# A change to a kernel

A Trainium2 kernel in Tile for eight cores. Each change is traced through the code before it is run; then its result is given, and at the end why.

## The inputs

From the reference program:

~~~python
kernel_name = 'mk_adaln_d1_jaxref_r4_ba4b26'
~~~

The reference program's inputs, by name, type and shape, before any split over the cores:

~~~text
L0_attn_inputs: bfloat16 [8, 1024, 256]
L0_attn_w_in: bfloat16 [768, 256]
L0_attn_w_out: bfloat16 [256, 256]
L0_attn_b_out: bfloat16 [256]
L0_ffn_W_r: bfloat16 [256, 256]
L0_ffn_W_k: bfloat16 [256, 256]
L0_ffn_W_v: bfloat16 [256, 256]
L0_ffn_mu_r: bfloat16 [256]
L0_ffn_mu_k: bfloat16 [256]
L0_c: bfloat16 [8, 256]
L0_wmod: bfloat16 [256, 1536]
~~~

## The kernel

This version passes the check below.

~~~python
import concourse.bass as bass
import concourse.tile as tile
from concourse import mybir
from concourse.libnrt import ArmIdentity, get_dma_mask_from_physical, logical_to_physical_core_id
BF = mybir.dt.bfloat16
F32 = mybir.dt.float32
ALU = mybir.AluOpType
ACT = mybir.ActivationFunctionType
AX = ("core_a", "core_b", "hbm")
NB = 8
H, HD = 16, 16
EPS = 1e-5
def input_shard_spec():
    return {"L0_attn_inputs": (AX, None, None), "L0_c": (AX, None)}
def _target(arm):
    base = arm.logical - arm.logical % 8
    phys = logical_to_physical_core_id(base)
    return phys, ArmIdentity(phys, n=128).pa
def kernel(tc, ins, outs):
    nc = tc.nc
    x_d, w_in_d, w_out_d, b_out_d = (ins[k] for k in ("L0_attn_inputs", "L0_attn_w_in", "L0_attn_w_out", "L0_attn_b_out"))
    wr_d, wk_d, wv_d = ins["L0_ffn_W_r"], ins["L0_ffn_W_k"], ins["L0_ffn_W_v"]
    mur_d, muk_d, c_d, wmod_d = ins["L0_ffn_mu_r"], ins["L0_ffn_mu_k"], ins["L0_c"], ins["L0_wmod"]
    out_d = outs[0]
    RING = 2
    LAG = 4
    import contextlib
    with contextlib.ExitStack() as st:
        cst = st.enter_context(tc.sbuf_pool(name="cst", bufs=1))
        wk = st.enter_context(tc.sbuf_pool(name="wk", bufs=3))
        pp = st.enter_context(tc.sbuf_pool(name="pp", bufs=LAG + 3))
        ps_s = st.enter_context(tc.psum_pool(name="ps_s", bufs=RING))
        ps_a = st.enter_context(tc.psum_pool(name="ps_a", bufs=1))
        ps_m = st.enter_context(tc.psum_pool(name="ps_m", bufs=7 - 2 * RING))
        st.enter_context(tc.manual_schedule())
        xs = cst.tile([128, NB, 256], BF, name="xs")
        xv = x_d[0, :, :].rearrange("(b p) d -> p b d", p=128)
        win = cst.tile([128, 6, 256], BF, name="win")
        wiv = w_in_d[:, :].rearrange("(k p) d -> p k d", p=128)
        wmod = cst.tile([128, 2, 1536], BF, name="wmod")
        wmv = wmod_d[:, :].rearrange("(k p) e -> p k e", p=128)
        ccol = cst.tile([128, 2], BF, name="ccol")
        bcol = cst.tile([128, 2], BF, name="bcol")
        mur = cst.tile([128, 2], BF, name="mur")
        muk = cst.tile([128, 2], BF, name="muk")
        wout = cst.tile([128, 2, 256], BF, name="wout")
        wr = cst.tile([128, 2, 256], BF, name="wr")
        wkk = cst.tile([128, 2, 256], BF, name="wkk")
        wv = cst.tile([128, 2, 256], BF, name="wv")
        nc.sync.dma_start(out=ccol[:], in_=c_d[0, :].rearrange("(k p) -> p k", p=128))
        nc.sync.dma_start(out=xs[:, 0:2, :], in_=xv[:, 0:2, :])
        nc.scalar.dma_start(out=win[:, 0:4, :], in_=wiv[:, 0:4, :])
        nc.sync.dma_start(out=wmod[:, :, 0:512], in_=wmv[:, :, 0:512])
        nc.scalar.dma_start(out=win[:, 4:6, :], in_=wiv[:, 4:6, :])
        nc.sync.dma_start(out=xs[:, 2:4, :], in_=xv[:, 2:4, :])
        nc.sync.dma_start(out=wmod[:, :, 512:1536], in_=wmv[:, :, 512:1536])
        for t, d in ((bcol, b_out_d), (mur, mur_d), (muk, muk_d)):
            nc.sync.dma_start(out=t[:], in_=d[:].rearrange("(k p) -> p k", p=128))
        for t, d in ((wout, w_out_d), (wr, wr_d), (wkk, wk_d), (wv, wv_d)):
            nc.sync.dma_start(out=t[:], in_=d[:, :].rearrange("(k p) d -> p k d", p=128))
        nc.sync.dma_start(out=xs[:, 4:8, :], in_=xv[:, 4:8, :])
        onesb = cst.tile([128, 512], BF, name="onesb")
        nc.vector.memset(onesb[:], 1.0)
        ident = cst.tile([128, 128], BF, name="ident")
        nc.gpsimd.affine_select(out=ident[:], in_=onesb[:, 0:128], compare_op=ALU.is_equal, fill=0.0, base=0,
                                pattern=[[-1, 128]], channel_multiplier=1)
        neghalf = cst.tile([128, 4], F32, name="neghalf")
        nc.gpsimd.memset(neghalf[:], -0.5)
        hm4 = cst.tile([128, 4, 2], F32, name="hm4")
        nc.gpsimd.memset(hm4[:], 0.25)
        nc.gpsimd.affine_select(out=hm4[:], in_=hm4[:], compare_op=ALU.is_ge, fill=0.0, base=0,
                                pattern=[[-16, 4], [-64, 2]], channel_multiplier=1)
        nc.gpsimd.affine_select(out=hm4[:], in_=hm4[:], compare_op=ALU.is_ge, fill=0.0, base=15,
                                pattern=[[16, 4], [64, 2]], channel_multiplier=-1)
        hm = cst.tile([128, 4], F32, name="hm")
        nc.vector.tensor_reduce(out=hm[:], in_=hm4[:], op=ALU.max, axis=mybir.AxisListType.X)
        KT = cst.tile([128, 2, 1024], BF, name="KT")
        QM = cst.tile([128, NB, 2, 4, 128], BF, name="QM")
        V = cst.tile([128, NB, H, HD + 1], BF, name="V")
        h2T = cst.tile([128, 2, 1026], BF, name="h2T")
        xb = cst.tile([128, NB, 256], BF, name="xb")
        y = cst.tile([128, NB, 256], BF, name="y")
        rec = cst.tile([128, NB, H], F32, name="rec")
        recv = cst.tile([128, 8, NB, 256], BF, name="recv")
        wu = ps_s.tile([128, 512], F32, name="wu", tag="S")
        for _ in range(9):
            nc.tensor.matmul(wu[:], lhsT=onesb[:, 0:128], rhs=onesb[:], start=True, stop=True)
        th = cst.tile([128, 2], F32, name="th")
        nc.scalar.activation(out=th[:], in_=ccol[:], func=ACT.Tanh, scale=0.5)
        ch = cst.tile([128, 2], F32, name="ch")
        nc.vector.tensor_scalar(out=ch[:], in0=ccol[:], scalar1=0.5, scalar2=None, op0=ALU.mult)
        silf = cst.tile([128, 2], F32, name="silf")
        nc.vector.scalar_tensor_tensor(out=silf[:], in0=th[:], scalar=1.0, in1=ch[:], op0=ALU.add, op1=ALU.mult)
        sil = cst.tile([128, 2, 2], BF, name="sil")
        nc.vector.tensor_copy(out=sil[:, :, 0], in_=silf[:])
        nc.vector.tensor_tensor(out=sil[:, :, 1], in0=silf[:], in1=sil[:, :, 0], op=ALU.subtract)
        def mod_cols(lo, hi):
            pm = ps_m.tile([128, hi - lo], F32, name="pmod", tag="m")
            for m in range(lo, hi):
                for k in range(2):
                    for s in range(2):
                        nc.tensor.matmul(pm[:, m - lo:m - lo + 1], lhsT=wmod[:, k, m * 128:(m + 1) * 128],
                                         rhs=sil[:, k, s:s + 1], start=(k + s == 0), stop=(k + s == 2))
            return pm
        modT = cst.tile([128, 12], F32, name="modT")
        winT = cst.tile([128, 2, 768], BF, name="winT")
        def ln_stats(src, name):
            st6 = wk.tile([128, 6], F32, name=name + "st", tag=name + "st")
            nc.vector.bn_stats(out=st6[:], in_=src)
            mv = wk.tile([128, 2], F32, name=name + "mv", tag=name + "mv")
            nc.vector.bn_aggr(out=mv[:], in_=st6[:])
            ve = wk.tile([128, 1], F32, name=name + "ve", tag=name + "ve")
            nc.vector.tensor_scalar(out=ve[:], in0=mv[:, 1:2], scalar1=EPS, scalar2=None, op0=ALU.add)
            rs = wk.tile([128, 1], F32, name=name + "rs", tag=name + "rs")
            nc.gpsimd.tensor_tensor(out=rs[:], in0=ve[:], in1=neghalf[:, 0:1], op=ALU.pow)
            return mv, rs
        def ln_apply(src, mv, rs, name):
            xn = wk.tile([128, 256], BF, name=name + "xn", tag=name + "xn")
            nc.vector.tensor_scalar(out=xn[:], in0=src, scalar1=mv[:, 0:1], scalar2=rs[:], op0=ALU.subtract, op1=ALU.mult)
            return xn
        def to_T(xn, dst, sc, bi, name):
            pt = ps_m.tile([128, 2, 128], BF, name=name, tag="m")
            for k in range(2):
                nc.tensor.transpose(pt[:, k, :], xn[:, k * 128:(k + 1) * 128], ident[:])
            for k in range(2):
                nc.vector.tensor_scalar(out=dst(k), in0=pt[:, k, :], scalar1=sc[:, k:k + 1], scalar2=bi[:, k:k + 1],
                                        op0=ALU.mult, op1=ALU.add)
        def prep(i, stats=None):
            if stats is None:
                stats = ln_stats(xs[:, i, :], "l1")
                yield 3
            xn = ln_apply(xs[:, i, :], *stats, "l1")
            yield
            hT = wk.tile([128, 2, 128], BF, name="hT", tag="hT")
            to_T(xn, lambda k: hT[:, k, :], modT[:, 2:4], modT[:, 0:2], "phT")
            yield
            pk = ps_m.tile([128, 2, 2, 128], F32, name="pqk", tag="m")
            for s in range(2):
                for g in range(2):
                    for k in range(2):
                        nc.tensor.matmul(pk[:, s, g, :], lhsT=winT[:, k, s * 256 + g * 128:s * 256 + (g + 1) * 128], rhs=hT[:, k, :],
                                         start=(k == 0), stop=(k == 1))
            qT = wk.tile([128, 2, 128], BF, name="qT", tag="qT")
            nc.vector.tensor_copy(out=qT[:], in_=pk[:, 0, :, :])
            nc.vector.tensor_copy(out=KT[:, :, i * 128:(i + 1) * 128], in_=pk[:, 1, :, :])
            for e in range(4):
                nc.vector.tensor_scalar(out=QM[:, i, :, e, :], in0=qT[:], scalar1=hm[:, e:e + 1], scalar2=None, op0=ALU.mult)
            yield
            pv = ps_m.tile([128, 256], F32, name="pv", tag="m")
            for k in range(2):
                nc.tensor.matmul(pv[:], lhsT=hT[:, k, :], rhs=winT[:, k, 512:768], start=(k == 0), stop=(k == 1))
            nc.vector.tensor_copy(out=V[:, i, :, 0:HD], in_=pv[:].rearrange("p (h d) -> p h d", h=H))
            yield
        W = {}
        gates = cst.tile([128, 4], F32, name="gates")
        mus = cst.tile([128, 8], F32, name="mus")
        bbc = cst.tile([128, 256], BF, name="bbc")
        def weights2():
            pm = mod_cols(4, 12)
            nc.vector.tensor_copy(out=modT[:, 4:12], in_=pm[:])
            yield
            nc.vector.tensor_scalar(out=modT[:, 8:10], in0=modT[:, 8:10], scalar1=1.0, scalar2=None, op0=ALU.add)
            sgs, abs_ = [], []
            for o, m, f in ((0, 4, 1.0), (2, 10, 0.5)):
                sg = cst.tile([128, 2], F32, name=f"sg{o}")
                nc.vector.tensor_scalar(out=sg[:], in0=modT[:, m:m + 2], scalar1=0.0, scalar2=2.0 * f, op0=ALU.is_ge, op1=ALU.mult)
                ab = cst.tile([128, 2], F32, name=f"ab{o}")
                nc.vector.tensor_scalar(out=ab[:], in0=modT[:, m:m + 2], scalar1=-1.0, scalar2=0.25, op0=ALU.mult, op1=ALU.max)
                sgs.append(sg), abs_.append(ab)
            for o, m, f in ((0, 4, 1.0), (2, 10, 0.5)):
                nc.vector.tensor_tensor(out=abs_[o // 2][:], in0=modT[:, m:m + 2], in1=abs_[o // 2][:], op=ALU.max)
            for o, m in ((0, mur), (4, muk)):
                nc.vector.tensor_copy(out=mus[:, o:o + 2], in_=m[:])
                nc.vector.tensor_scalar(out=mus[:, o + 2:o + 4], in0=m[:], scalar1=-1.0, scalar2=1.0, op0=ALU.mult, op1=ALU.add)
            for o, m, f in ((0, 4, 1.0), (2, 10, 0.5)):
                nc.vector.scalar_tensor_tensor(out=gates[:, o:o + 2], in0=sgs[o // 2][:], scalar=-f, in1=abs_[o // 2][:], op0=ALU.add, op1=ALU.mult)
            yield
            bg = cst.tile([128, 2], F32, name="bg")
            nc.vector.tensor_tensor(out=bg[:], in0=bcol[:], in1=gates[:, 0:2], op=ALU.mult)
            bls = []
            for k in range(2):
                bl = cst.tile([128, 128], BF, name=f"bl{k}")
                nc.vector.tensor_scalar(out=bl[:], in0=onesb[:, 0:128], scalar1=bg[:, k:k + 1], scalar2=None, op0=ALU.mult)
                bls.append(bl)
            yield
            pb = ps_m.tile([128, 256], F32, name="pb", tag="m")
            for k in range(2):
                nc.tensor.matmul(pb[:, k * 128:(k + 1) * 128], lhsT=bls[k][:], rhs=ident[:], start=True, stop=True)
            nc.vector.tensor_copy(out=bbc[:], in_=pb[:])
            yield
            def tr(src, name):
                pt = ps_m.tile([128, 2, 256], BF, name=name, tag="m")
                for k in range(2):
                    for e in range(2):
                        nc.tensor.transpose(pt[:, k, e * 128:(e + 1) * 128], src[:, e, k * 128:(k + 1) * 128], ident[:])
                return pt
            for src, o, name in ((wout, 0, "woT"), (wv, 2, "wvT")):
                g = cst.tile([128, 2, 256], BF, name=name + "g")
                for e in range(2):
                    nc.vector.tensor_scalar(out=g[:, e, :], in0=src[:, e, :], scalar1=gates[:, o + e:o + e + 1], scalar2=None, op0=ALU.mult)
                yield
                pt = tr(g, name + "p")
                t = cst.tile([128, 2, 256], BF, name=name)
                nc.vector.tensor_copy(out=t[:], in_=pt[:])
                W[name] = t
                yield
            for src, o, name in ((wkk, 4, "wkT"), (wr, 0, "wrT")):
                pt = tr(src, name + "p")
                W[name] = [cst.tile([128, 2, 256], BF, name=f"{name}{s}") for s in range(2)]
                for s in range(2):
                    for k in range(2):
                        nc.vector.tensor_scalar(out=W[name][s][:, k, :], in0=pt[:, k, :], scalar1=mus[:, o + 2 * s + k:o + 2 * s + k + 1], scalar2=None, op0=ALU.mult)
                yield
        A = {}
        def normalise(i, acc):
            nc.vector.reciprocal(out=rec[:, i, :], in_=acc[:, :, HD])
            A[i] = cst.tile([128, H, HD], BF, name=f"A{i}")
            nc.vector.tensor_tensor(out=A[i][:], in0=acc[:, :, 0:HD], in1=rec[:, i, :].unsqueeze(2).to_broadcast([128, H, HD]), op=ALU.mult)
        def post(i):
            pt = ps_m.tile([128, 2, 128], BF, name="paT", tag="m")
            Af = A[i][:].rearrange("p h d -> p (h d)")
            for k in range(2):
                nc.tensor.transpose(pt[:, k, :], Af[:, k * 128:(k + 1) * 128], ident[:])
            aT = wk.tile([128, 2, 128], BF, name="aT", tag="aT")
            nc.vector.tensor_copy(out=aT[:], in_=pt[:])
            nc.gpsimd.tensor_tensor(out=xb[:, i, :], in0=xs[:, i, :], in1=bbc[:], op=ALU.add)
            yield
            po = ps_m.tile([128, 256], F32, name="po", tag="m")
            for k in range(2):
                nc.tensor.matmul(po[:], lhsT=aT[:, k, :], rhs=W["woT"][:, k, :], start=(k == 0), stop=(k == 1))
            x1 = wk.tile([128, 256], BF, name="x1", tag="x1")
            nc.vector.tensor_tensor(out=x1[:], in0=po[:], in1=xb[:, i, :], op=ALU.add)
            stats = ln_stats(x1[:], "l2")
            yield 3
            xn = ln_apply(x1[:], *stats, "l2")
            yield
            o = 2 + i * 128
            to_T(xn, lambda k: h2T[:, k, o:o + 128], modT[:, 8:10], modT[:, 6:8], "ph2T")
            yield
            pk = ps_m.tile([128, 2, 128], F32, name="pfk", tag="m")
            for d in range(2):
                n = 0
                for s in range(2):
                    for k in range(2):
                        nc.tensor.matmul(pk[:, d, :], lhsT=W["wkT"][s][:, k, d * 128:(d + 1) * 128], rhs=h2T[:, k, o - s:o - s + 128], start=(n == 0), stop=(n == 3))
                        n += 1
            kr = wk.tile([128, 2, 128], BF, name="kr", tag="kr")
            nc.vector.tensor_scalar(out=kr[:], in0=pk[:], scalar1=0.0, scalar2=None, op0=ALU.max)
            k2 = wk.tile([128, 2, 128], BF, name="k2", tag="k2")
            nc.vector.tensor_tensor(out=k2[:], in0=kr[:], in1=kr[:], op=ALU.mult)
            yield
            pr = ps_m.tile([128, 256], F32, name="pfr", tag="m")
            n = 0
            for s in range(2):
                for k in range(2):
                    nc.tensor.matmul(pr[:], lhsT=h2T[:, k, o - s:o - s + 128], rhs=W["wrT"][s][:, k, :], start=(n == 0), stop=(n == 3))
                    n += 1
            t = wk.tile([128, 256], BF, name="t", tag="t")
            nc.scalar.activation(out=t[:], in_=pr[:], func=ACT.Tanh, scale=0.5)
            yield
            pv = ps_m.tile([128, 256], F32, name="pfv", tag="m")
            for d in range(2):
                nc.tensor.matmul(pv[:], lhsT=k2[:, d, :], rhs=W["wvT"][:, d, :], start=(d == 0), stop=(d == 1))
            u = wk.tile([128, 256], BF, name="u", tag="u")
            nc.vector.scalar_tensor_tensor(out=u[:], in0=t[:], scalar=1.0, in1=pv[:], op0=ALU.add, op1=ALU.mult)
            nc.vector.tensor_tensor(out=y[:, i, :], in0=x1[:], in1=u[:], op=ALU.add)
            yield
        ov = out_d[:, :, :].rearrange("r (b p) d -> p r b d", p=128)
        with tc.collective(replica_groups=[list(range(8))], shared_outs=[recv[:]], sems=NB) as cc:
            def send(i):
                for arm in tc.SwitchCoreId([mybir.EngineType.Pool, mybir.EngineType.SP], n=128):
                    phys, pa = _target(arm)
                    r = arm.logical % 8
                    if r:
                        cc.remote_dma(recv[:, r, i, :], y[:, i, :], remote_sem=cc.sems[i], pid=pa.pnc, routing_id=pa.rid,
                                      dma_engine_mask=get_dma_mask_from_physical(int(arm), phys))
                    else:
                        if i == 0:
                            cc.wait_entry_barrier(synchronizes=[recv[:]])
                        tot = 0
                        for q in range(int(arm) // 8 * 8, int(arm) // 8 * 8 + 8):
                            if q != int(arm):
                                tot += bin(get_dma_mask_from_physical(q, int(arm))).count("1")
                        cc.wait_inc(cc.sems[i], tot, acquire=[recv[:, 1:8, i, :]])
                        nc.sync.dma_start(out=ov[:, 0, i, :], in_=y[:, i, :])
                        nc.sync.dma_start(out=ov[:, 1:8, i, :], in_=recv[:, 1:8, i, :])
            units = [(i, j, g) for i in range(NB) for j in [i] + list(range(i)) for g in range(2)]
            N = len(units)
            first_of = {i: min(n for n, x in enumerate(units) if x[0] == i) for i in range(NB)}
            last_of = {i: max(n for n, x in enumerate(units) if x[0] == i) for i in range(NB)}
            acc = {}
            pend = {}
            def scores(n):
                i, j, g = units[n]
                S = ps_s.tile([128, 2, 4, 128], F32, name="S", tag="S")
                for t in range(2):
                    b = 64 * t
                    nc.tensor.matmul(S[:, t], lhsT=KT[b:b + 64, g, j * 128:(j + 1) * 128], rhs=QM[b:b + 64, i, g],
                                     start=True, stop=True, tile_position=(b, 0))
                P = pp.tile([128, 8, 128], BF, name="P", tag="P")
                nc.scalar.activation(out=P[:], in_=S[:].rearrange("p t e q -> p (t e) q"), func=ACT.Exp)
                if j == i:
                    nc.gpsimd.affine_select(out=P[:], in_=P[:], compare_op=ALU.is_ge, fill=0.0, base=0,
                                            pattern=[[0, 8], [1, 128]], channel_multiplier=-1)
                pend[n] = P
            def values(n):
                i, j, g = units[n]
                P = pend.pop(n)
                if n == first_of[i]:
                    acc[i] = ps_a.tile([128, H, HD + 1], F32, name="acc", tag="acc")
                for e in range(8):
                    h = g * 8 + e
                    nc.tensor.matmul(acc[i][:, h, :], lhsT=P[:, e, :], rhs=V[:, j, h, :],
                                     start=(n == first_of[i] and e == 0), stop=(n == last_of[i] and e == 7), skip_group_check=True)
                if n == last_of[i]:
                    normalise(i, acc.pop(i))
            st0 = ln_stats(xs[:, 0, :], "l1")
            st1 = ln_stats(xs[:, 1, :], "l1")
            nc.gpsimd.memset(V[:, :, :, HD:HD + 1], 1.0)
            nc.gpsimd.memset(h2T[:, :, 0:2], 0.0)
            pT = [ps_s.tile([128, 4, 256], BF, name="pwT", tag="S") for k in range(1)]
            for e in range(4):
                for k in range(2):
                    nc.tensor.transpose(pT[0][:, e, k * 128:(k + 1) * 128], win[:, e, k * 128:(k + 1) * 128], ident[:])
            pm = mod_cols(0, 4)
            nc.vector.tensor_copy(out=modT[:, 0:2], in_=pm[:, 0:2])
            nc.vector.tensor_scalar(out=modT[:, 2:4], in0=pm[:, 2:4], scalar1=1.0, scalar2=None, op0=ALU.add)
            nc.scalar.activation(out=winT[:, :, 0:512].rearrange("p k (e f) -> p e k f", e=4),
                                 in_=pT[0][:].rearrange("p e (k f) -> p e k f", k=2), func=ACT.Copy)
            pT2 = ps_s.tile([128, 2, 256], BF, name="pwT2", tag="S")
            for e in range(2):
                for k in range(2):
                    nc.tensor.transpose(pT2[:, e, k * 128:(k + 1) * 128], win[:, 4 + e, k * 128:(k + 1) * 128], ident[:])
            nc.scalar.activation(out=winT[:, :, 512:768].rearrange("p k (e f) -> p e k f", e=2),
                                 in_=pT2[:].rearrange("p e (k f) -> p e k f", k=2), func=ACT.Copy)
            for _ in prep(0, st0):
                pass
            class Side:
                def __init__(self, name, gen, at):
                    self.name, self.gen, self.at = name, gen, at
            side = []
            done = set()
            sends = []
            def advance(x, now, gap):
                try:
                    w = next(x.gen)
                    x.at = now + max(gap, w or 0) if gap > 1 else now + 1
                except StopIteration:
                    side.remove(x)
                    done.add(x.name)
                    if x.name[0] == "o":
                        sends.append((now + 3, int(x.name[1:])))
            def step(now, rate, gap=2):
                ran = 0
                for x in list(side):
                    if ran < rate and x.at <= now:
                        advance(x, now, gap)
                        ran += 1
            def flush_sends(now):
                for x in list(sends):
                    if x[0] <= now:
                        send(x[1])
                        sends.remove(x)
            preps = [1, 2, 3, 4, 5, 6, 7]
            start_at = {1: 0, 2: 0, 3: 3, 4: 8, 5: 16, 6: 28, 7: 42}
            for i in range(1, NB):
                side.append(Side(f"p{i}", prep(i, st1 if i == 1 else None), start_at[i]))
            side.insert(2, Side("w", weights2(), 1))
            n = 0
            while n < N + LAG:
                if n < N:
                    i = units[n][0]
                    while i and f"p{i}" not in done:
                        advance([x for x in side if x.name == f"p{i}"][0], n, 1)
                    scores(n)
                if n >= LAG:
                    m = n - LAG
                    values(m)
                    if m == last_of[units[m][0]]:
                        side.append(Side(f"o{units[m][0]}", post(units[m][0]), n + 1))
                step(n, 2, 2 if n > 6 else 1)
                flush_sends(n)
                n += 1
            while side or sends:
                step(n, 3, 1)
                flush_sends(n)
                n += 1
~~~

## The check

Each version is built for the chip and then run in the instruction-level simulator with its race detector on. The run must end, and the outputs must be finite and agree with the reference within bounds. A version can fail by a data race, a semaphore race, a deadlock, NaN or inf, wrong values, a read of memory that it has not written, or a refusal by the build. The simulator fills memory that was never written with NaN and refuses most reads of bytes that still belong to an earlier tile. Tile gives a tile its slot at its first write; tiles of one tag take their slots in the order in which the code first writes them, while other ready work may be reordered; a deadlock over slots is found when the kernel is built.

## Change 1, to the kernel above

~~~diff
--- before.py
+++ after.py
@@ -27,7 +27,7 @@
     import contextlib
     with contextlib.ExitStack() as st:
         cst = st.enter_context(tc.sbuf_pool(name="cst", bufs=1))
-        wk = st.enter_context(tc.sbuf_pool(name="wk", bufs=3))
+        wk = st.enter_context(tc.sbuf_pool(name="wk", bufs=8))
         pp = st.enter_context(tc.sbuf_pool(name="pp", bufs=LAG + 3))
         ps_s = st.enter_context(tc.psum_pool(name="ps_s", bufs=RING))
         ps_a = st.enter_context(tc.psum_pool(name="ps_a", bufs=1))
@@ -47,11 +47,11 @@
         wr = cst.tile([128, 2, 256], BF, name="wr")
         wkk = cst.tile([128, 2, 256], BF, name="wkk")
         wv = cst.tile([128, 2, 256], BF, name="wv")
-        nc.sync.dma_start(out=ccol[:], in_=c_d[0, :].rearrange("(k p) -> p k", p=128))
         nc.sync.dma_start(out=xs[:, 0:2, :], in_=xv[:, 0:2, :])
-        nc.scalar.dma_start(out=win[:, 0:4, :], in_=wiv[:, 0:4, :])
+        nc.scalar.dma_start(out=ccol[:], in_=c_d[0, :].rearrange("(k p) -> p k", p=128))
+        nc.sync.dma_start(out=win[:, 0:4, :], in_=wiv[:, 0:4, :])
         nc.sync.dma_start(out=wmod[:, :, 0:512], in_=wmv[:, :, 0:512])
-        nc.scalar.dma_start(out=win[:, 4:6, :], in_=wiv[:, 4:6, :])
+        nc.sync.dma_start(out=win[:, 4:6, :], in_=wiv[:, 4:6, :])
         nc.sync.dma_start(out=xs[:, 2:4, :], in_=xv[:, 2:4, :])
         nc.sync.dma_start(out=wmod[:, :, 512:1536], in_=wmv[:, :, 512:1536])
         for t, d in ((bcol, b_out_d), (mur, mur_d), (muk, muk_d)):
@@ -83,17 +83,9 @@
         rec = cst.tile([128, NB, H], F32, name="rec")
         recv = cst.tile([128, 8, NB, 256], BF, name="recv")
         wu = ps_s.tile([128, 512], F32, name="wu", tag="S")
-        for _ in range(9):
+        for _ in range(6):
             nc.tensor.matmul(wu[:], lhsT=onesb[:, 0:128], rhs=onesb[:], start=True, stop=True)
-        th = cst.tile([128, 2], F32, name="th")
-        nc.scalar.activation(out=th[:], in_=ccol[:], func=ACT.Tanh, scale=0.5)
-        ch = cst.tile([128, 2], F32, name="ch")
-        nc.vector.tensor_scalar(out=ch[:], in0=ccol[:], scalar1=0.5, scalar2=None, op0=ALU.mult)
-        silf = cst.tile([128, 2], F32, name="silf")
-        nc.vector.scalar_tensor_tensor(out=silf[:], in0=th[:], scalar=1.0, in1=ch[:], op0=ALU.add, op1=ALU.mult)
         sil = cst.tile([128, 2, 2], BF, name="sil")
-        nc.vector.tensor_copy(out=sil[:, :, 0], in_=silf[:])
-        nc.vector.tensor_tensor(out=sil[:, :, 1], in0=silf[:], in1=sil[:, :, 0], op=ALU.subtract)
         def mod_cols(lo, hi):
             pm = ps_m.tile([128, hi - lo], F32, name="pmod", tag="m")
             for m in range(lo, hi):
@@ -113,26 +105,36 @@
             nc.vector.tensor_scalar(out=ve[:], in0=mv[:, 1:2], scalar1=EPS, scalar2=None, op0=ALU.add)
             rs = wk.tile([128, 1], F32, name=name + "rs", tag=name + "rs")
             nc.gpsimd.tensor_tensor(out=rs[:], in0=ve[:], in1=neghalf[:, 0:1], op=ALU.pow)
-            return mv, rs
+            return mv[:, 0:1], rs[:]
+        mv1 = cst.tile([128, NB, 2], F32, name="mv1")
+        ve1 = cst.tile([128, NB], F32, name="ve1")
+        rs1 = cst.tile([128, NB], F32, name="rs1")
+        def ln1_moments(i):
+            st6 = wk.tile([128, 6], F32, name="l1st", tag="l1st")
+            nc.vector.bn_stats(out=st6[:], in_=xs[:, i, :])
+            nc.vector.bn_aggr(out=mv1[:, i, :], in_=st6[:])
+        def ln1_rstd(lo, hi):
+            nc.vector.tensor_scalar(out=ve1[:, lo:hi], in0=mv1[:, lo:hi, 1], scalar1=EPS, scalar2=None, op0=ALU.add)
+            nc.gpsimd.tensor_tensor(out=rs1[:, lo:hi], in0=ve1[:, lo:hi], in1=neghalf[:, 0:hi - lo], op=ALU.pow)
         def ln_apply(src, mv, rs, name):
             xn = wk.tile([128, 256], BF, name=name + "xn", tag=name + "xn")
-            nc.vector.tensor_scalar(out=xn[:], in0=src, scalar1=mv[:, 0:1], scalar2=rs[:], op0=ALU.subtract, op1=ALU.mult)
+            nc.vector.tensor_scalar(out=xn[:], in0=src, scalar1=mv, scalar2=rs, op0=ALU.subtract, op1=ALU.mult)
             return xn
-        def to_T(xn, dst, sc, bi, name):
+        def to_T(xn, dst, sc, bi, name, act=False):
             pt = ps_m.tile([128, 2, 128], BF, name=name, tag="m")
             for k in range(2):
                 nc.tensor.transpose(pt[:, k, :], xn[:, k * 128:(k + 1) * 128], ident[:])
             for k in range(2):
-                nc.vector.tensor_scalar(out=dst(k), in0=pt[:, k, :], scalar1=sc[:, k:k + 1], scalar2=bi[:, k:k + 1],
-                                        op0=ALU.mult, op1=ALU.add)
-        def prep(i, stats=None):
-            if stats is None:
-                stats = ln_stats(xs[:, i, :], "l1")
-                yield 3
-            xn = ln_apply(xs[:, i, :], *stats, "l1")
+                if act and k == 0:
+                    nc.scalar.activation(out=dst(k), in_=pt[:, k, :], func=ACT.Identity, scale=sc[:, k:k + 1], bias=bi[:, k:k + 1])
+                else:
+                    nc.vector.tensor_scalar(out=dst(k), in0=pt[:, k, :], scalar1=sc[:, k:k + 1], scalar2=bi[:, k:k + 1],
+                                            op0=ALU.mult, op1=ALU.add)
+        def prep(i, early=False):
+            xn = ln_apply(xs[:, i, :], mv1[:, i, 0:1], rs1[:, i:i + 1], "l1")
             yield
             hT = wk.tile([128, 2, 128], BF, name="hT", tag="hT")
-            to_T(xn, lambda k: hT[:, k, :], modT[:, 2:4], modT[:, 0:2], "phT")
+            to_T(xn, lambda k: hT[:, k, :], modT[:, 2:4], modT[:, 0:2], "phT", act=early)
             yield
             pk = ps_m.tile([128, 2, 2, 128], F32, name="pqk", tag="m")
             for s in range(2):
@@ -142,7 +144,10 @@
                                          start=(k == 0), stop=(k == 1))
             qT = wk.tile([128, 2, 128], BF, name="qT", tag="qT")
             nc.vector.tensor_copy(out=qT[:], in_=pk[:, 0, :, :])
-            nc.vector.tensor_copy(out=KT[:, :, i * 128:(i + 1) * 128], in_=pk[:, 1, :, :])
+            if early:
+                nc.scalar.activation(out=KT[:, :, i * 128:(i + 1) * 128], in_=pk[:, 1, :, :], func=ACT.Copy)
+            else:
+                nc.vector.tensor_copy(out=KT[:, :, i * 128:(i + 1) * 128], in_=pk[:, 1, :, :])
             for e in range(4):
                 nc.vector.tensor_scalar(out=QM[:, i, :, e, :], in0=qT[:], scalar1=hm[:, e:e + 1], scalar2=None, op0=ALU.mult)
             yield
@@ -150,6 +155,13 @@
             for k in range(2):
                 nc.tensor.matmul(pv[:], lhsT=hT[:, k, :], rhs=winT[:, k, 512:768], start=(k == 0), stop=(k == 1))
             nc.vector.tensor_copy(out=V[:, i, :, 0:HD], in_=pv[:].rearrange("p (h d) -> p h d", h=H))
+            yield
+        def ln1_late():
+            for i in range(4, NB):
+                ln1_moments(i)
+                if i % 2:
+                    yield
+            ln1_rstd(4, NB)
             yield
         W = {}
         gates = cst.tile([128, 4], F32, name="gates")
@@ -216,7 +228,7 @@
             nc.vector.reciprocal(out=rec[:, i, :], in_=acc[:, :, HD])
             A[i] = cst.tile([128, H, HD], BF, name=f"A{i}")
             nc.vector.tensor_tensor(out=A[i][:], in0=acc[:, :, 0:HD], in1=rec[:, i, :].unsqueeze(2).to_broadcast([128, H, HD]), op=ALU.mult)
-        def post(i):
+        def post(i, tail=False):
             pt = ps_m.tile([128, 2, 128], BF, name="paT", tag="m")
             Af = A[i][:].rearrange("p h d -> p (h d)")
             for k in range(2):
@@ -235,7 +247,7 @@
             xn = ln_apply(x1[:], *stats, "l2")
             yield
             o = 2 + i * 128
-            to_T(xn, lambda k: h2T[:, k, o:o + 128], modT[:, 8:10], modT[:, 6:8], "ph2T")
+            to_T(xn, lambda k: h2T[:, k, o:o + 128], modT[:, 8:10], modT[:, 6:8], "ph2T", act=tail)
             yield
             pk = ps_m.tile([128, 2, 128], F32, name="pfk", tag="m")
             for d in range(2):
@@ -314,27 +326,51 @@
                                      start=(n == first_of[i] and e == 0), stop=(n == last_of[i] and e == 7), skip_group_check=True)
                 if n == last_of[i]:
                     normalise(i, acc.pop(i))
-            st0 = ln_stats(xs[:, 0, :], "l1")
-            st1 = ln_stats(xs[:, 1, :], "l1")
+            ln1_moments(0)
+            th = cst.tile([128, 2], F32, name="th")
+            nc.scalar.activation(out=th[:], in_=ccol[:], func=ACT.Tanh, scale=0.5)
+            ch = cst.tile([128, 2], F32, name="ch")
+            nc.vector.tensor_scalar(out=ch[:], in0=ccol[:], scalar1=0.5, scalar2=None, op0=ALU.mult)
+            silf = cst.tile([128, 2], F32, name="silf")
+            nc.vector.scalar_tensor_tensor(out=silf[:], in0=th[:], scalar=1.0, in1=ch[:], op0=ALU.add, op1=ALU.mult)
+            nc.vector.tensor_copy(out=sil[:, :, 0], in_=silf[:])
+            nc.vector.tensor_tensor(out=sil[:, :, 1], in0=silf[:], in1=sil[:, :, 0], op=ALU.subtract)
+            ln1_moments(1)
+            ln1_rstd(0, 2)
             nc.gpsimd.memset(V[:, :, :, HD:HD + 1], 1.0)
             nc.gpsimd.memset(h2T[:, :, 0:2], 0.0)
-            pT = [ps_s.tile([128, 4, 256], BF, name="pwT", tag="S") for k in range(1)]
+            pT = ps_s.tile([128, 4, 256], BF, name="pwT", tag="S")
             for e in range(4):
                 for k in range(2):
-                    nc.tensor.transpose(pT[0][:, e, k * 128:(k + 1) * 128], win[:, e, k * 128:(k + 1) * 128], ident[:])
+                    nc.tensor.transpose(pT[:, e, k * 128:(k + 1) * 128], win[:, e, k * 128:(k + 1) * 128], ident[:])
+            nc.scalar.activation(out=winT[:, :, 0:256].rearrange("p k (e f) -> p e k f", e=2),
+                                 in_=pT[:, 0:2, :].rearrange("p e (k f) -> p e k f", k=2), func=ACT.Copy)
+            xns = prep(0, True), prep(1, True)
+            for x in xns:
+                next(x)
+            nc.vector.tensor_copy(out=winT[:, :, 256:512].rearrange("p k (e f) -> p e k f", e=2),
+                                  in_=pT[:, 2:4, :].rearrange("p e (k f) -> p e k f", k=2))
             pm = mod_cols(0, 4)
             nc.vector.tensor_copy(out=modT[:, 0:2], in_=pm[:, 0:2])
             nc.vector.tensor_scalar(out=modT[:, 2:4], in0=pm[:, 2:4], scalar1=1.0, scalar2=None, op0=ALU.add)
-            nc.scalar.activation(out=winT[:, :, 0:512].rearrange("p k (e f) -> p e k f", e=4),
-                                 in_=pT[0][:].rearrange("p e (k f) -> p e k f", k=2), func=ACT.Copy)
+            next(xns[0])
+            next(xns[1])
+            next(xns[0])
             pT2 = ps_s.tile([128, 2, 256], BF, name="pwT2", tag="S")
             for e in range(2):
                 for k in range(2):
                     nc.tensor.transpose(pT2[:, e, k * 128:(k + 1) * 128], win[:, 4 + e, k * 128:(k + 1) * 128], ident[:])
             nc.scalar.activation(out=winT[:, :, 512:768].rearrange("p k (e f) -> p e k f", e=2),
                                  in_=pT2[:].rearrange("p e (k f) -> p e k f", k=2), func=ACT.Copy)
-            for _ in prep(0, st0):
-                pass
+            scores(0)
+            scores(1)
+            next(xns[1])
+            ln1_moments(2)
+            ln1_moments(3)
+            ln1_rstd(2, 4)
+            for x in xns:
+                for _ in x:
+                    pass
             class Side:
                 def __init__(self, name, gen, at):
                     self.name, self.gen, self.at = name, gen, at
@@ -353,7 +389,7 @@
             def step(now, rate, gap=2):
                 ran = 0
                 for x in list(side):
-                    if ran < rate and x.at <= now:
+                    if ran < rate and x.at <= now and (x.name[0] != "o" or "w" in done):
                         advance(x, now, gap)
                         ran += 1
             def flush_sends(now):
@@ -361,12 +397,11 @@
                     if x[0] <= now:
                         send(x[1])
                         sends.remove(x)
-            preps = [1, 2, 3, 4, 5, 6, 7]
-            start_at = {1: 0, 2: 0, 3: 3, 4: 8, 5: 16, 6: 28, 7: 42}
-            for i in range(1, NB):
-                side.append(Side(f"p{i}", prep(i, st1 if i == 1 else None), start_at[i]))
-            side.insert(2, Side("w", weights2(), 1))
-            n = 0
+            done |= {"p0", "p1"}
+            for name, gen, at in (("p2", prep(2), 2), ("p3", prep(3), 3), ("l", ln1_late(), 6), ("w", weights2(), 5),
+                                  ("p4", prep(4), 12), ("p5", prep(5), 18), ("p6", prep(6), 28), ("p7", prep(7), 42)):
+                side.append(Side(name, gen, at))
+            n = 2
             while n < N + LAG:
                 if n < N:
                     i = units[n][0]
@@ -377,8 +412,8 @@
                     m = n - LAG
                     values(m)
                     if m == last_of[units[m][0]]:
-                        side.append(Side(f"o{units[m][0]}", post(units[m][0]), n + 1))
-                step(n, 2, 2 if n > 6 else 1)
+                        side.append(Side(f"o{units[m][0]}", post(units[m][0], units[m][0] == NB - 1), n + 1))
+                step(n, 2, 1 if n < 8 or n > 58 else 2)
                 flush_sends(n)
                 n += 1
             while side or sends:
~~~

### Trace

1. The hunks in order.
- `wk` goes from `bufs=3` to `bufs=8`: SBUF space.
- DMA issue: `ccol` moves to the scalar queue, and both `win` loads move to sync.
- Warm-up matmuls go from 9 to 6; the `th`/`ch`/`silf`/`sil` chain moves below, and `sil` stays allocated.
- `ln_stats` returns APs; new `mv1`, `ve1`, `rs1`, `ln1_moments`, `ln1_rstd`; `ln_apply` takes APs; `to_T` gains `act`; `prep` gains `early`.
- `prep` copies K by ScalarE when early; `ln1_late` is new.
- `post` gains `tail`.
- The prologue is reordered: `pT` evacuated in two halves, two preps interleaved, `scores(0)` and `scores(1)` issued early.
- `step` gates "o" sides on "w"; the side list and `start_at` change; `n = 2`; rates change.

2. SBUF space, per partition. `wk` tags in bytes: l1st 24, l1xn 512, hT 512, qT 512, l2st 24, l2mv 8, l2ve 4, l2rs 4, aT 512, x1 512, l2xn 512, kr 512, k2 512, t 512, u 512. Ten tags of 512 give 5120; small ones, counted at 128 each, give at most 640, so 5760 per buf and 46080 for 8. Large `cst`: xs 4096, win 3072, wmod 6144, four weights 4096, onesb 1024, ident 256, KT 4096, QM 8·2·4·128·2 = 16384, V 8·272·2 = 4352, h2T 4104, xb 4096, y 4096, rec 512, recv 32768, winT 3072, bbc 512, bl 512, woTg/woT/wvTg/wvT 4096, wkT/wrT four at 1024 = 4096, A 8·512 = 4096. Sum about 105.4 KB, plus small tiles at about 3 KB. `pp` is 7·2048 = 14336. Total near 169 KB against about 208 KiB. Space closes.

3. PSUM: `ps_s` with RING 2 and S of 128·8·4 = 4096 bytes is 2 banks each, 4 banks; `ps_a` acc 16·17·4 = 1088 bytes, 1 bank; `ps_m` 3 banks. Total 8, unchanged. `pT` is 4·256·2 = 2048 bytes, one bank inside an S slot.

4. Are the new operands legal? `ln1_rstd` uses `neghalf[:, 0:hi - lo]`: widths 2, 2, 4 against a `[128, 4]` tile. `mv1[:, lo:hi, 1]` is `[128, hi-lo]` with stride 2, matching `ve1[:, lo:hi]`. GpSimd works on SBUF only. `ACT.Identity` with per-partition F32 scale and bias from `modT` reads bf16 PSUM and writes SBUF; the ScalarE page lists scale and bias as pointer operands, and any read dtype from PSUM is allowed. `bn_aggr(out=mv1[:, i, :])` writes two fp32. All shapes hold.

5. The halves of `winT`: `winT[:, :, 0:256]` viewed `p k (e f) -> p e k f`, e=2, f=128: `[128,2,2,128]`; `pT[:, 0:2, :]` as `p e (k f) -> p e k f`: the same. The second covers 256:512 from `pT[:, 2:4, :]`. ScalarE and VectorE thus both read one PSUM bank. Can they collide? The Trainium skill's PSUM page says simultaneous reads of one bank × quadrant by two engines raise a collision. Tile's tracker serializes any same-bank pair of two engines within a tensor, so the pair is ordered. The same covers `to_T` with `act`: ScalarE k=0 and VectorE k=1 on one `pt`; and `pk` early: VectorE reads `pk[:, 0]` and ScalarE `pk[:, 1]` of one bank.

6. The two preps by hand. `next` on each runs `ln_apply`, reading `mv1[:, 0/1, 0:1]` and `rs1`, written by `ln1_moments(0)`, `ln1_moments(1)`, `ln1_rstd(0, 2)` above. Then `mod_cols(0, 4)` needs `sil`, whose two columns are written after `ln1_moments(0)`, before this call. `modT[:, 0:4]` is written, then `next(xns[0])` does to_T(0), `next(xns[1])` to_T(1), `next(xns[0])` QK(0). QK reads `winT[:, k, 0:512]`: both halves already written. `mod_cols` is called with `ps_m` "m": pmod, phT0, phT1, pqk0: four tiles in 3 slots. pqk0 waits for pmod, whose readers precede. Closed.

7. S slots with 2 bufs: wu, pwT, pwT2, S0, S1. pwT2 takes wu's slot after the warm-up; S0 takes pwT's slot after both evacuations; S1 takes pwT2's after its ScalarE copy. All those readers are emitted earlier and none depends on a later S tile. Is there a cycle on ScalarE in-order? ScalarE order: Tanh, winT first half, hT0 k=0, hT1 k=0, KT0, winT V part, Exp0, Exp1, then KT1. Each depends only on earlier emitted work. No cycle.

8. What do `scores(0)` and `scores(1)` read? units for i=0: j in [0], g 0 and 1, so units 0 and 1 are (0,0,0), (0,0,1). They read KT block 0 and QM block 0, all written by the second `next` stage of prep(0). j == i, so `affine_select` masks P. `pend[0]`, `pend[1]` set. Does the `V` read arrive too early? No `values` here. Then `next(xns[1])` performs QK(1): pqk1 in slot m. The last loop drains both: pv0, pv1 read `winT[:, k, 512:768]`, written. V block 1.0 column by memset precedes.

9. Main loop from n=2. Unit 2 is (1,1,0). `while i and f"p{i}" not in done` : p1 is in done. N = 2·36 = 72. first_of[2] = 6: `p2` starts at 2; if unfinished at 6 it is advanced. p2 reads `rs1[:, 2:3]`, written by `ln1_rstd(2, 4)`. p3 likewise.

10. Could p4 run before `l`? `l` at 6: `ln1_late` yields after i=5, after i=7, then `ln1_rstd` and yield. p4 at 12. step rate 2, list order p2, p3, l, w, ... At n=2: p2 (only); at 3: p2, p3; 4: p2, p3; 5: p2, p3 (p2 has 4 yields, and the fifth next ends it). n=6: the while sees p2 not in done and advances it to StopIteration before scores(6). Then step: p3, l. n=7: p3 (fourth chunk), l. At n=8 gap 2: p3 end, l's third next, which contains `ln1_rstd(4, 8)`, if l.at is 8 (at 7 gap 1 gives at 8). So rstd is emitted at n=8, before p4 at 12. Forced p4 is at first_of[4] = 20. Closed. xs[:, 4:8] comes from its DMA.

11. The "w" gate. With o0 appended at m=1, n=5, post would read `W["woT"]` and `bbc`; it waits for "w". w at 5. n=5: p2, p3 take the two turns. 6: p3, l. 7: p3, l. 8: p3 ends, l; note `list(side)` is a copy, so the removal is harmless. 9: w first. w has 1+1+1+1+4+2 = 10 yields, 11 nexts at gap 2 from about 9: done near n=29–31, with `l` ending at 10. Later "o" sides then start in order: o0, o1, o2, o3 queued; list order keeps them after p5..p7.

12. Does post order matter? post(i) reads `h2T[:, k, o-1 : o+127]`, needing the last column of block i−1 from post(i−1). Under the old code, o(i−1) became due earlier, with no gate to hold it. Now o0, o1 and o2 are released together with rate 2. x order in the list is o0, o1, ... ; each `advance` with gap 2 sets `at`. Stages: 1 paT, 2 x1 and stats (yield 3), 3 xn, 4 to_T, 5 reads. Every o has the same cadence and the lower index precedes in the list, is advanced first when due, and has its at no later; o1 can never overtake o0, and at equal stage o0 comes first in the pass. A tie needs o0 to be eligible whenever o1 is: o1 started no earlier and receives the same or later gaps, except when gap changes from 2 to 1 at n > 58 or in the final phase. o(i) would need to reach stage 5 before o(i−1) finishes stage 4, two stages apart; a lead lost by one tick is at most equality. The read of h2T by block i therefore follows the write in emission.

13. Live `wk` tiles with several posts at once: x1 lives from stage 2 to the end. The gate permits up to 4 posts in flight, first-write order o0, o1...; with bufs=8, and only NB=8 posts in all, x1 never recycles. The same holds for aT, k2, t. The hT of prep crosses yields, also 8 for 8 preps. A tiles are separate. `ps_m` tiles are used up within one stage each, so no slot is held across yields.

14. `pp` bufs 7: P live count at scores(n) before values(n−4) is 5. In the prologue two are pending. values(0) at n=4: `acc[0]` is first written; acc bufs=1, normalise(0) precedes values(2). V block 0 and 1 are drained by then.

15. Exit: "o" ends only after "w" done, and w is finished in the loop, so the tail loop cannot spin. sends for i=0 come first? o0 ends first by step 12, so `wait_entry_barrier` under `i == 0` is issued before other sends. sends append in order with now + 3; `flush_sends` walks in order. The semaphore `cc.sems[i]` is per block, totals unchanged.

16. Tail: post(7, True) uses ScalarE for k=0 to h2T, VectorE k=1: distinct bytes. modT[:, 8:10] and 6:8 written by weights2. The variable named `x` in `for x in xns` does not shadow later closures harmfully. `done` is defined before `done |=`, at the same function level as its definition; `step` only reads it, so no unbound local. `preps` and `start_at` are removed with no reader left.

17. No fault found. The riskiest accesses are the early read of `rs1[:, 4:5]` by p4, closed by `ln1_rstd(4, NB)` at n=8, and the ordered h2T halo with gated posts, closed by the list order in `step`. What remains is small risk in builder checks. Forecast: it passes.

Verdict before the run: it passes the check (chance of passing: 87 in 100).

### Result

The version passed the check.

## Why change 1 passed

A near version deadlocked:

~~~text
concourse.bass_interp.DeadlockException: Deadlock detected!
Tile x1_1162 (needed by I-1163, InstTensorTensor from kernel.py::244) is waiting for a slot of tag 'x1' (without tag= or offset=, a tile's tag is its name) of pool 'wk' (bufs=3); all of that tag's slots are held by x1_1023, x1_968, x1_981.
Tile pfr_1224 (needed by I-1225, InstMatmult from kernel.py::268) is waiting for a slot of tag 'm' of pool 'ps_m' (bufs=3); all of that tag's slots are held by pfk_1185, pfk_1198, po_1159.
If the tiles on a line above must be live at the same time, raise bufs= for their tag or give some of them another tag.
[cut]
~~~

From that version to this one:

~~~diff
--- before.py
+++ after.py
@@ -28,5 +28,5 @@
     with contextlib.ExitStack() as st:
         cst = st.enter_context(tc.sbuf_pool(name="cst", bufs=1))
-        wk = st.enter_context(tc.sbuf_pool(name="wk", bufs=3))
+        wk = st.enter_context(tc.sbuf_pool(name="wk", bufs=8))
         pp = st.enter_context(tc.sbuf_pool(name="pp", bufs=LAG + 3))
         ps_s = st.enter_context(tc.psum_pool(name="ps_s", bufs=RING))
~~~

The place most open to breakage is `x1` in `post`. It is written in the second stage and last read in the seventh, by `out=y[:, i, :], in0=x1[:]`. The added gate `(x.name[0] != "o" or "w" in done)` keeps every post back until `weights2` ends, at n=28 by the `step` schedule. By then o0 to o3 are queued. o0, o1 and o2 write `x1` at n=31, 31 and 32; o3 writes a fourth at n=38, while o0's last read is emitted only at n=42.

With `bufs=3` that fourth tile has no slot, as the message says: x1_1162 waits on three holders. The second line fits the same schedule: po_1159 is likely the operand of that stalled add. The two `pfk` tiles are likely o1 and o2 at n=39, their VectorE readers behind the add. pfr_1224 is then likely o0's sixth stage, needed before o0's `x1` can be released. The cycle closes.

`bufs=8` covers the eight posts, so no `x1` waits. The rule, from the code and the message: a tag does not block itself when it has as many slots as tiles live together in emission order; with fewer, a write can wait on a read that is emitted after it. The kernel before the change had `bufs=3` but no gate, so posts became due block by block.

On a chip. No chip run of this version is shown, and a pass in the simulator leaves that open.

The trace in hindsight. Step 13 decided it: "with bufs=8, and only NB=8 posts in all, x1 never recycles". False steps:
- 8: KT block 0 and QM block 0 are written by the third `next` of prep(0), not the second; the second is `to_T`. It still precedes `scores(0)`.
- 10: "n=7: p3 (fourth chunk)" is the fifth; p3 ends at n=7, not 8.
- 11: "w first" at n=9: w's first call is at n=8, and it ends at n=28, not "n=29–31".
- 12: "Every o has the same cadence": o0 goes 29, 31, 34, while o3 goes 33, 38. Nor is a lower index's `at` always no later: at n=30 o2 (`at` 16) runs while o0 and o1 stand at 31. The emission order of the halo still holds when the `step` schedule is followed: each block's fourth stage comes before the next block's fifth.
- 13: "up to 4 posts in flight": at n=40 o4 also starts, making five, though four hold `x1`.
Step 17 named `rs1` and the halo as riskiest; the near run shows it was `x1` depth. The pass settles the SBUF space and the builder doubts.

To carry over. When a change holds back side generators behind a gate, simulate their release and count how many tiles of each tag live across yields are open together, then compare that with `bufs` of the pool.
